# A change to a kernel

A Trainium2 kernel in raw Bass. Each change is traced through the code before it is run; then its result is given, and at the end why.

## The inputs

From the reference program:

~~~python
kernel_name = 'mk_metaformer_d1_conv_nchw512_r4_11ce72'
~~~

The reference program's inputs, by name, type and shape:

~~~text
x: float32 [4, 128, 16, 16]
L0_conv_gamma: float32 [128]
L0_conv_beta: float32 [128]
L0_conv_Wqkv: float32 [384, 128]
L0_conv_bqkv: float32 [384]
L0_conv_Wproj: float32 [128, 128]
L0_conv_bproj: float32 [128]
L0_ffn_qidx: int32 [128, 128]
L0_ffn_scales: float32 [1024]
L0_ffn_W: float32 [128, 128]
~~~

## The kernel

This version passes the check below. Lines that stand in the diff are not repeated here, as marked.

~~~python
from contextlib import ExitStack
import concourse.bass as bass
from concourse import mybir
ALU = mybir.AluOpType
ACT = mybir.ActivationFunctionType
AX_X = mybir.AxisListType.X
F32 = mybir.dt.float32
F32R = mybir.dt.float32r
I32 = mybir.dt.int32
NF4 = [-1.0, -0.6961928009986877, -0.5250730514526367, -0.39491748809814453, -0.28444138169288635,
       -0.18477343022823334, -0.09105003625154495, 0.0, 0.07958029955625534, 0.16093020141124725,
       0.24611230194568634, 0.33791524171829224, 0.44070982933044434, 0.5626170039176941,
       0.7229568362236023, 1.0]
NF4_BLOCK = 16
EPS_CHANNEL = 1e-6
EPS_ATTN = 1e-5
EPS_FFN = 1e-5
def metaformer_kernel(nc, x, gamma, beta, wqkv, bqkv, wproj, bproj, qidx, scales, wffn, out):
    B, C, HH, WW = x.shape
    T = HH * WW
    NH = 8
    D = C // NH
    P = 128
    NT = T // P
    TERMS = 4
    SROWS = TERMS * D
    MROWS = 2
# ... lines 28 to 39 stand in the diff
    col = lambda v: v.rearrange("(c a) -> c a", a=1)
    with ExitStack() as ctx:
        def sb(name, shape, dt=F32):
            return ctx.enter_context(nc.sbuf_tensor(name, shape, dt))
        def pb(name, shape):
            return ctx.enter_context(nc.psum_tensor(name, shape, F32))
        def sem(name):
            return ctx.enter_context(nc.semaphore(name))
        xs = sb("xs", [P, B, T])
# ... lines 49 to 65 stand in the diff
        st6 = sb("st6", [P, 2, B, NT, 6])
# ... lines 67 to 83 stand in the diff
        ot = sb("ot", [P, 2, T])
# ... lines 85 to 108 stand in the diff
        pe_s, ex_ok, pe_av, os_ok = sem("pe_s"), sem("ex_ok"), sem("pe_av"), sem("os_ok")
        pe_on, rden_ok, on_ok, pe_ot, ot_ok = (sem(n) for n in ("pe_on", "rden_ok", "on_ok", "pe_ot", "ot_ok"))
# ... lines 111 to 130 stand in the diff
                sp.wait_ge(res_ok, b + 1)
# ... lines 132 to 144 stand in the diff
                sp.dma_start(stk[SROWS:SROWS + MROWS, b, h0:h0 + GH, Q, :].bitcast(F32), mt[:, g % 2, :].bitcast(F32)).then_inc(m_in[g % 2], 16)
                if g == NGRP - 2:
                    store(0)
            for b in range(1, B):
                store(b)
# ... lines 150 to 208 stand in the diff
                act.activation(lnv[:, 0, b, :], mv[:, 0, b, :, 1], ACT.Ln, bias=eps1[:, 0:1], scale=1.0 + EPS_ATTN).then_inc(ln1, 1)
                act.wait_ge(ln1, b + 1)
                act.activation(rstd[:, 0, b, :], lnv[:, 0, b, :], ACT.Exp, scale=-0.5).then_inc(r1, 1)
            def affine(b):
# ... lines 213 to 279 stand in the diff
                for t in range(NT):
                    dve.wait_ge(bn, NT * b + t + 1)
                    dve.bn_aggr(mv[:, which, b, t, :], st6[:, which, b, t, :]).then_inc(mvs, 1)
# ... lines 283 to 390 stand in the diff
                pe.wait_ge(x_in[b], 16)
                for t in range(NT):
                    last = turn(front(b)[:, t * C:(t + 1) * C], xs[:, b, t * P:(t + 1) * P])
                last.then_inc(pe_xt, 1)
# ... lines 395 to 544 stand in the diff
_INS = ['x', 'L0_conv_gamma', 'L0_conv_beta', 'L0_conv_Wqkv', 'L0_conv_bqkv', 'L0_conv_Wproj', 'L0_conv_bproj',
        'L0_ffn_qidx', 'L0_ffn_scales', 'L0_ffn_W']
def kernel(**inputs):
    import numpy as _np
    import concourse.bacc as _bacc
    from concourse import mybir as _mybir
    from concourse.bass_utils import run_bass_kernel_spmd as _run
    nc = _bacc.Bacc("TRN2", target_bir_lowering=False, num_devices=1)
    arrays, args = {}, []
    for name in _INS:
        a = _np.ascontiguousarray(inputs[name])
        arrays[f"in_{name}_dram"] = a
        args.append(nc.dram_tensor(f"in_{name}_dram", a.shape, _mybir.dt.from_np(a.dtype), kind="ExternalInput").ap())
    shape = inputs['x'].shape
    out = nc.dram_tensor("out_0_dram", shape, _mybir.dt.float32, kind="ExternalOutput").ap()
    metaformer_kernel(nc, *args, out)
    r = _run(nc, [arrays], core_ids=[0])
    return r.results[0]["out_0_dram"]
~~~

## The check

Each version is built for the chip and then run in the instruction-level simulator with its race detector on. The run must end, and the outputs must be finite and agree with the reference within bounds. A version can fail by a data race, a semaphore race, a deadlock, NaN or inf, wrong values, a read of memory that it has not written, or a refusal by the build. The simulator fills memory that was never written with NaN and refuses most reads of bytes that still belong to an earlier tile.

## Change 1, to the kernel above

~~~diff
--- before.py
+++ after.py
@@ -28,12 +28,14 @@
     GH = 4
     NG = NH // GH
     NGRP = B * NG
-    UH = 2
-    NU = B * NH // UH
     NB = B * NH
-    LAG = 4
-    NE = 4
-    EW = UH * NT * T
+    NM, NX = 3, 2
+    EARLY = 2
+    LAG = 12
+    DVE_FROM = 2
+    MT_AT = 8
+    NM_STEP = 1
+    NE = 8
     assert C == P and NT == 2 and D == 16 and T == 256
     x_v = x.rearrange("b c h w -> b c (h w)")
     out_v = out.rearrange("b c h w -> b c (h w)")
@@ -49,17 +51,18 @@
         xb = sb("xb", [P, B, T])
         ident = sb("ident", [P, P])
         gcol, bcol, bpcol = sb("gcol", [P, 1]), sb("bcol", [P, 1]), sb("bpcol", [P, 1])
+        bvcol = sb("bvcol", [P, 1])
+        bpv = sb("bpv", [P, 1])
         bqk = sb("bqk", [P, 2])
-        bv = sb("bv", [P, NH, D])
         wqkv_n = sb("wqkv_n", [P, 3, C])
         wproj_n, wffn_n = sb("wproj_n", [P, C]), sb("wffn_n", [P, C])
         wqk_t = sb("wqk_t", [P, 2, D, NH])
         wv_t = sb("wv_t", [P, NH, D])
-        wproj_t, wffn_t = sb("wproj_t", [P, C]), sb("wffn_t", [P, C])
+        wx_t = sb("wx_t", [P, 2, C])
+        wproj_t, wffn_t = wx_t[:, 0, :], wx_t[:, 1, :]
         qidx_i, qidx_f = sb("qidx_i", [P, C], I32), sb("qidx_f", [P, C])
         scale_s = sb("scale_s", [P, C // NF4_BLOCK])
-        pick = sb("pick", [P, 2, C])
-        lora = sb("lora", [P, 2, C])
+        pick = sb("pick", [P, len(NF4), C])
         lora_s = sb("lora_s", [P, C // NF4_BLOCK, NF4_BLOCK])
         w2_t = sb("w2_t", [P, C])
         eps1, eps2 = sb("eps1", [P, 1]), sb("eps2", [P, 1])
@@ -67,17 +70,17 @@
         mv = sb("mv", [P, 2, B, NT, 2])
         lnv = sb("lnv", [P, 2, B, NT])
         rstd = sb("rstd", [P, 2, B, NT])
-        tn = sb("tn", [P, 2, NT, C])
-        tc = sb("tc", [P, 2, T])
+        tn = sb("tn", [P, B, NT, C])
+        tc = sb("tc", [P, B, T])
         KHI, KLO, QHI, QLO = range(4)
         hl = sb("hl", [P, B, 4, T], F32R)
         K, Q = 0, 1
-        stk = sb("stk", [SROWS + MROWS, B, NH, 2, T], F32R)
+        stk = sb("stk", [P, B, NH, 2, T], F32R)
         vp = sb("vp", [P, B, NT, NH, 32])
         mx = sb("mx", [P, 2, NT, GH])
         nm = sb("nm", [P, 2, NT, MROWS, GH], F32R)
         mt = sb("mt", [MROWS * GH, 2, T], F32R)
-        ex = sb("ex", [P, NE, UH, NT, T])
+        ex = sb("ex", [P, NE, NT, T])
         os_ = sb("os_", [P, 2, NG, T])
         rden = sb("rden", [P, 2, NT, NH])
         on = sb("on", [P, 2, NT, NH, D])
@@ -85,24 +88,27 @@
         t2n = sb("t2n", [P, 2, NT, C])
         t2c = sb("t2c", [P, 2, T])
         res = sb("res", [P, B, T])
-        SE = pb("SE", [P, 2, 2 * 512])
-        SM = pb("SM", [P, 2, 512])
+        SE = pb("SE", [P, NX, NT * T])
+        SM = pb("SM", [P, NM, NT * T])
         OB = pb("OB", [P, NG, T])
+        TA = pb("TA", [P, 512])
         TB = pb("TB", [P, 512])
         def front(b):
-            return SE[:, b // 2, (b % 2) * 512:(b % 2 + 1) * 512]
+            return (SE[:, 0, :], SE[:, 1, :], OB[:, :, :].rearrange("p g q -> p (g q)"), TA[:, :])[b]
+        def qk_bank(b):
+            return SM[:, b, :] if b < NM else TB[:, :]
         x_in = [sem(f"x_in{b}") for b in range(B)]
         wqkv_in, affine_in, bqk_in, bv_in = sem("wqkv_in"), sem("affine_in"), sem("bqk_in"), sem("bv_in")
         wproj_in, wffn_in, nf4_in, bproj_in = sem("wproj_in"), sem("wffn_in"), sem("nf4_in"), sem("bproj_in")
         ident_zero, ident_ok, eps_ok = sem("ident_zero"), sem("ident_ok"), sem("eps_ok")
-        ones_ok, vones_ok, xb_ok = sem("ones_ok"), sem("vones_ok"), sem("xb_ok")
+        fill_dve, fill_pool, pe_bpv, bpv_ok = sem("fill_dve"), sem("fill_pool"), sem("pe_bpv"), sem("bpv_ok")
+        vones_ok, xb_ok = sem("vones_ok"), sem("xb_ok")
         nf4_step, lora_ok = sem("nf4_step"), sem("lora_ok")
         pe_w, w_ok, pe_w2, w2_ok, pe_wx, wx_ok = (sem(n) for n in ("pe_w", "w_ok", "pe_w2", "w2_ok", "pe_wx", "wx_ok"))
         pe_xt, bn1, mv1, ln1, r1, tn_ok = (sem(n) for n in ("pe_xt", "bn1", "mv1", "ln1", "r1", "tn_ok"))
         pe_tc, tc_ok, pe_qk, hi_ok, lo_ok = (sem(n) for n in ("pe_tc", "tc_ok", "pe_qk", "hi_ok", "lo_ok"))
         pe_v, v_ok = sem("pe_v"), sem("v_ok")
-        stk_sp = [sem(f"stk_sp{b}") for b in range(B)]
-        stk_pool = [sem(f"stk_pool{b}") for b in range(B)]
+        stk_in = [sem(f"stk_in{b}") for b in range(B)]
         pe_max, max_ok, nmh_ok, nml_ok = sem("pe_max"), sem("max_ok"), sem("nmh_ok"), sem("nml_ok")
         pe_mt, mt_ok = sem("pe_mt"), sem("mt_ok")
         m_in = [sem("m_in0"), sem("m_in1")]
@@ -111,20 +117,48 @@
         pe_x1, bn2, mv2, ln2, r2, t2n_ok = (sem(n) for n in ("pe_x1", "bn2", "mv2", "ln2", "r2", "t2n_ok"))
         pe_t2, t2c_ok, pe_f, res_ok = (sem(n) for n in ("pe_t2", "t2c_ok", "pe_f", "res_ok"))
         stored = sem("stored")
-        def exp_unit(s):
-            return s - LAG if 0 <= s - LAG < NU else None
+        def max_head(s):
+            return s if s < NB else None
+        def exp_head(s):
+            return s - LAG if 0 <= s - LAG < NB else None
+        def group(s, first):
+            g, r = divmod(s - first, GH)
+            return g if r == 0 and 0 <= g < NGRP else None
+        def mt_group(s):
+            return group(s, MT_AT)
+        def nm_group(v, step):
+            return group(v, GH + NM_STEP * step)
         def av_group(s):
-            g, odd = divmod(s - LAG - 2, 2)
-            return g if not odd and 0 <= g < NGRP else None
-        def mt_group(s):
-            g, odd = divmod(s - 2, 2)
-            return g if not odd and 0 <= g < NGRP else None
-        def tail(s, k):
-            b, r = divmod(s - k - (LAG + 4), 2 * NG)
+            return group(s, LAG + GH + 1)
+        ON, OT, X1, LN2, T2, FFN = 1, 3, 5, 6, 8, 10
+        def tail(s, at):
+            b, r = divmod(s - at - (LAG + NH + 1), NH)
             return b if r == 0 and 0 <= b < B else None
-        STEPS = NU + LAG + 8
-        W2_STEP = LAG + 3
+        STEPS = NB + LAG + 1 + FFN + 1
+        W2_STEP = LAG + NH
         block = ctx.enter_context(nc.Block())
+        def keep_output(eng, copy, s):
+            g = av_group(s)
+            if g is not None and (g // NG >= DVE_FROM) == (eng is nc.vector):
+                b, gi = divmod(g, NG)
+                eng.wait_ge(pe_av, g + 1)
+                if b >= 2 and gi == 0:
+                    eng.wait_ge(pe_on, b - 1)
+                copy(os_[:, b % 2, gi, :], OB[:, gi, :]).then_inc(os_ok, 1)
+        def keep_ot(eng, copy, s):
+            b = tail(s, OT)
+            if b is not None and (b >= DVE_FROM) == (eng is nc.vector):
+                eng.wait_ge(pe_ot, b + 1)
+                if b >= 2:
+                    eng.wait_ge(pe_f, b - 1)
+                copy(ot[:, b % 2, :], TA[:, 0:T]).then_inc(ot_ok, 1)
+        def keep_t2(eng, copy, s):
+            b = tail(s, T2)
+            if b is not None and (b >= DVE_FROM) == (eng is nc.vector):
+                eng.wait_ge(pe_t2, b + 1)
+                if b >= 2:
+                    eng.wait_ge(pe_f, b - 1)
+                copy(t2c[:, b % 2, :], TB[:, 0:T]).then_inc(t2c_ok, 1)
         @block.sync
         def _(sp):
             def store(b):
@@ -132,13 +166,24 @@
                 sp.dma_start(out_v[b], res[:, b, :]).then_inc(stored, 16)
             sp.dma_start(xs[:, 0, :], x_v[0]).then_inc(x_in[0], 16)
             sp.dma_start(wqkv_n[:, :, :], wqkv.rearrange("(a p) c -> p a c", p=P)).then_inc(wqkv_in, 16)
-            for b in range(1, B):
-                sp.dma_start(xs[:, b, :], x_v[b]).then_inc(x_in[b], 16)
+            sp.dma_start(xs[:, 1, :], x_v[1]).then_inc(x_in[1], 16)
+            sp.dma_start(xs[:, 2, :], x_v[2]).then_inc(x_in[2], 16)
+            sp.dma_start(xs[:, 3, :], x_v[3]).then_inc(x_in[3], 16)
+            with nc.allow_non_contiguous_dma(reason="small vectors, one element per partition"):
+                for part in (1, 0):
+                    sp.dma_start(bqk[:, part:part + 1], bqkv.rearrange("(h p d a) -> p d h a", h=NH, p=3, a=1)[part]).then_inc(bqk_in, 16)
+            sp.dma_start(wproj_n[:, :], wproj).then_inc(wproj_in, 16)
+            sp.dma_start(wffn_n[:, :], wffn).then_inc(wffn_in, 16)
+            sp.dma_start(qidx_i[:, :], qidx).then_inc(nf4_in, 16)
+            sp.dma_start(scale_s[:, :], scales.rearrange("(o j) -> o j", o=P)).then_inc(nf4_in, 16)
             for b in range(B):
                 sp.wait_ge(hi_ok, 2 * b + 2)
-                sp.dma_start(stk[0:D, b, :, :, :].bitcast(F32), hl[:, b, KHI:QHI + 1:2, :].bitcast(F32)).then_inc(stk_sp[b], 16)
+                sp.dma_start(stk[0:D, b, :, :, :].bitcast(F32), hl[:, b, KHI:QHI + 1:2, :].bitcast(F32)).then_inc(stk_in[b], 16)
+                sp.wait_ge(lo_ok, 2 * b + 1)
+                sp.dma_start(stk[D:2 * D, b, :, :, :].bitcast(F32), hl[:, b, KLO:QHI + 1, :].bitcast(F32)).then_inc(stk_in[b], 16)
                 sp.wait_ge(lo_ok, 2 * b + 2)
-                sp.dma_start(stk[D:2 * D, b, :, :, :].bitcast(F32), hl[:, b, KLO:QHI + 1, :].bitcast(F32)).then_inc(stk_sp[b], 16)
+                sp.dma_start(stk[2 * D:3 * D, b, :, :, :].bitcast(F32), hl[:, b, KHI:QLO + 1:3, :].bitcast(F32)).then_inc(stk_in[b], 16)
+                sp.dma_start(stk[3 * D:4 * D, b, :, :, :].bitcast(F32), hl[:, b, KLO:QLO + 1:2, :].bitcast(F32)).then_inc(stk_in[b], 16)
             for g in range(NGRP):
                 b, h0 = g // NG, GH * (g % NG)
                 sp.wait_ge(mt_ok, g + 1)
@@ -150,59 +195,49 @@
             sp.wait_ge(stored, 16 * B)
         @block.gpsimd
         def _(pool):
-            with nc.allow_non_contiguous_dma(reason="small vector, one element per partition"):
-                for part in (0, 1):
-                    pool.dma_start(bqk[:, part:part + 1], bqkv.rearrange("(h p d a) -> p d h a", h=NH, p=3, a=1)[part]).then_inc(bqk_in, 16)
-                pool.dma_start(bpcol[:, :], col(bproj)).then_inc(bproj_in, 16)
             pool.memset(ident[:, :], 0.0).then_inc(ident_zero, 1)
             pool.wait_ge(ident_zero, 1)
             pool.affine_select(out=ident[:, :], in_=ident[:, :], compare_op=ALU.not_equal, fill=1.0, base=0,
                                pattern=[[-1, P]], channel_multiplier=1).then_inc(ident_ok, 1)
-            pool.dma_start(qidx_i[:, :], qidx).then_inc(nf4_in, 16)
-            pool.dma_start(scale_s[:, :], scales.rearrange("(o j) -> o j", o=P)).then_inc(nf4_in, 16)
+            def fill(b, part, value, n):
+                if n:
+                    pool.wait_ge(fill_pool, n)
+                pool.memset(stk[SROWS:P, b, :, part, :].bitcast(F32), value).then_inc(fill_pool, 1)
+            pool.wait_ge(ident_ok, 1)
+            fill(0, Q, 0.0, 0)
+            pool.wait_ge(fill_pool, 1)
             pool.memset(vp[:, :, :, :, D:32].rearrange("p b t h d -> p (b t h) d"), 1.0).then_inc(vones_ok, 1)
-            for b in range(B):
-                pool.wait_ge(hi_ok, 2 * b + 2)
-                pool.wait_ge(lo_ok, 2 * b + 2)
-                pool.dma_start(stk[2 * D:3 * D, b, :, :, :].bitcast(F32), hl[:, b, KHI:QLO + 1:3, :].bitcast(F32)).then_inc(stk_pool[b], 16)
-                pool.dma_start(stk[3 * D:4 * D, b, :, :, :].bitcast(F32), hl[:, b, KLO:QLO + 1:2, :].bitcast(F32)).then_inc(stk_pool[b], 16)
-                if b == 0:
-                    pool.wait_ge(vones_ok, 1)
-                    for c in range(B):
-                        if c:
-                            pool.wait_ge(ones_ok, c)
-                        pool.memset(stk[SROWS:SROWS + MROWS, c, :, K, :].bitcast(F32), 1.0).then_inc(ones_ok, 1)
-            pool.wait_ge(ones_ok, B)
+            with nc.allow_non_contiguous_dma(reason="small vectors, one element per partition"):
+                pool.dma_start(bvcol[:, :], bqkv.rearrange("(h p d a) -> p h d a", h=NH, p=3, a=1)[2]).then_inc(bv_in, 16)
+                pool.dma_start(bpcol[:, :], col(bproj)).then_inc(bproj_in, 16)
+            pool.wait_ge(vones_ok, 1)
+            for b in (1, 2):
+                fill(b, K, 1.0, 2 * b - 1)
+                fill(b, Q, 0.0, 2 * b)
+            pool.wait_ge(fill_pool, 5)
             pool.wait_ge(nf4_in, 32)
             pool.tensor_copy(qidx_f[:, :], qidx_i[:, :]).then_inc(nf4_step, 1)
             pool.wait_ge(nf4_step, 1)
-            n = 1
             for k, value in enumerate(NF4):
-                dst = lora[:, 0, :] if k == 0 else pick[:, k % 2, :]
-                pool.tensor_scalar(dst, qidx_f[:, :], float(k), value, ALU.is_equal, ALU.mult).then_inc(nf4_step, 1)
-                n += 1
+                pool.tensor_scalar(pick[:, k, :], qidx_f[:, :], float(k), value, ALU.is_equal, ALU.mult).then_inc(nf4_step, 1)
+            n, half = 1 + len(NF4), len(NF4) // 2
+            while half:
                 pool.wait_ge(nf4_step, n)
-                if k:
-                    pool.tensor_tensor(lora[:, k % 2, :], lora[:, (k - 1) % 2, :], dst, ALU.add).then_inc(nf4_step, 1)
-                    n += 1
-                    pool.wait_ge(nf4_step, n)
-            last = lora[:, (len(NF4) - 1) % 2, :].rearrange("o (j k) -> o j k", k=NF4_BLOCK)
-            pool.tensor_tensor(lora_s[:, :, :], last,
+                pool.tensor_tensor(pick[:, 0:half, :], pick[:, 0:half, :], pick[:, half:2 * half, :], ALU.add).then_inc(nf4_step, 1)
+                n, half = n + 1, half // 2
+            pool.wait_ge(nf4_step, n)
+            pool.tensor_tensor(lora_s[:, :, :], pick[:, 0, :].rearrange("o (j k) -> o j k", k=NF4_BLOCK),
                                scale_s[:, :].unsqueeze(2).to_broadcast([P, C // NF4_BLOCK, NF4_BLOCK]),
                                ALU.mult).then_inc(lora_ok, 1)
-            pool.wait_ge(bproj_in, 16)
-            for b in range(B):
-                pool.wait_ge(x_in[b], 16)
-                pool.tensor_scalar(xb[:, b, :], xs[:, b, :], bpcol[:, 0:1], None, ALU.add).then_inc(xb_ok, 1)
+            pool.wait_ge(lora_ok, 1)
+            fill(3, K, 1.0, 5)
+            fill(3, Q, 0.0, 6)
         @block.scalar
         def _(act):
+            act.preload_act_table_set("natural_log_exp_and_others")
             with nc.allow_non_contiguous_dma(reason="small vectors, one element per partition"):
                 act.dma_start(gcol[:, :], col(gamma)).then_inc(affine_in, 16)
                 act.dma_start(bcol[:, :], col(beta)).then_inc(affine_in, 16)
-            act.preload_act_table_set("natural_log_exp_and_others")
-            act.dma_start(bv[:, :, :], bqkv.rearrange("(h p d) -> p h d", h=NH, p=3)[2].partition_broadcast(P)).then_inc(bv_in, 16)
-            act.dma_start(wproj_n[:, :], wproj).then_inc(wproj_in, 16)
-            act.dma_start(wffn_n[:, :], wffn).then_inc(wffn_in, 16)
             act.wait_ge(eps_ok, 2)
             def norm1_rstd(b):
                 act.wait_ge(mv1, NT * (b + 1))
@@ -213,67 +248,74 @@
                 act.wait_ge(pe_tc, b + 1)
                 if b == 0:
                     act.wait_ge(affine_in, 32)
-                if b >= 2:
-                    act.wait_ge(pe_v, b - 1)
-                act.activation(tc[:, b % 2, :], front(b)[:, T:2 * T], ACT.Identity, bias=bcol[:, 0:1],
+                act.activation(tc[:, b, :], front(b)[:, T:2 * T], ACT.Identity, bias=bcol[:, 0:1],
                                scale=gcol[:, 0:1]).then_inc(tc_ok, 1)
             def split_hi(b):
                 act.wait_ge(pe_qk, b + 1)
                 if b == 0:
                     act.wait_ge(bqk_in, 32)
-                act.activation(hl[:, b, KHI, :], SM[:, b % 2, 0:T], ACT.Identity, bias=bqk[:, 1:2]).then_inc(hi_ok, 1)
-                act.activation(hl[:, b, QHI, :], SM[:, b % 2, T:2 * T], ACT.Identity, bias=bqk[:, 0:1]).then_inc(hi_ok, 1)
+                act.activation(hl[:, b, KHI, :], qk_bank(b)[:, 0:T], ACT.Identity, bias=bqk[:, 1:2]).then_inc(hi_ok, 1)
+                act.activation(hl[:, b, QHI, :], qk_bank(b)[:, T:2 * T], ACT.Identity, bias=bqk[:, 0:1]).then_inc(hi_ok, 1)
+            def keep_v(b):
+                act.wait_ge(pe_v, b + 1)
+                if b == 0:
+                    act.wait_ge(vones_ok, 1)
+                act.activation(vp[:, b, :, :, 0:D].rearrange("p t h d -> p (t h) d"),
+                               front(b)[:, 0:NT * C].rearrange("p (x d) -> p x d", d=D), ACT.Copy).then_inc(v_ok, 1)
             norm1_rstd(0)
             norm1_rstd(1)
             affine(0)
-            split_hi(0)
             norm1_rstd(2)
             affine(1)
-            split_hi(1)
+            split_hi(0)
             norm1_rstd(3)
             affine(2)
+            split_hi(1)
+            act.wait_ge(pe_wx, 1)
+            act.activation(wx_t[:, :, :].rearrange("c a o -> c (a o)"), TB[:, 0:2 * C], ACT.Copy).then_inc(wx_ok, 1)
+            affine(3)
+            keep_v(0)
             split_hi(2)
-            affine(3)
+            act.wait_ge(pe_bpv, 1)
+            act.wait_ge(bproj_in, 16)
+            act.activation(bpv[:, :], TB[:, 0:1], ACT.Identity, bias=bpcol[:, 0:1]).then_inc(bpv_ok, 1)
+            keep_v(1)
             split_hi(3)
-            act.wait_ge(pe_wx, 1)
-            act.activation(wproj_t[:, :], OB[:, 0, 0:C], ACT.Copy).then_inc(wx_ok, 1)
-            act.activation(wffn_t[:, :], OB[:, 0, C:2 * C], ACT.Copy).then_inc(wx_ok, 1)
+            keep_v(2)
+            keep_v(3)
+            act.wait_ge(bpv_ok, 1)
+            for b in range(B):
+                act.wait_ge(x_in[b], 16)
+                act.activation(xb[:, b, :], xs[:, b, :], ACT.Identity, bias=bpv[:, 0:1]).then_inc(xb_ok, 1)
+            copy = lambda dst, src: act.activation(dst, src, ACT.Copy)
             for s in range(STEPS):
-                u = exp_unit(s)
-                if u is not None:
-                    act.wait_ge(pe_s, u + 1)
-                    if u >= NE:
-                        act.wait_ge(pe_av, (u - NE) // 2 + 1)
-                    act.activation(ex[:, u % NE, :, :, :].rearrange("p h t q -> p (h t q)"), SE[:, u % 2, :], ACT.Exp,
-                                   scale=float(D) ** -0.5).then_inc(ex_ok, 1)
-                b = tail(s, 0)
-                if b is not None:
-                    act.wait_ge(pe_av, NG * (b + 1))
-                    if b >= 2:
-                        act.wait_ge(pe_on, b - 1)
-                    act.activation(os_[:, b % 2, :, :], OB[:, :, :], ACT.Copy).then_inc(os_ok, 1)
-                b = tail(s, 2)
-                if b is not None:
-                    act.wait_ge(pe_ot, b + 1)
-                    if b >= 2:
-                        act.wait_ge(pe_f, b - 1)
-                    act.activation(ot[:, b % 2, :], TB[:, 0:T], ACT.Copy).then_inc(ot_ok, 1)
-                b = tail(s, 3)
+                g = mt_group(s)
+                if g is not None:
+                    act.wait_ge(pe_mt, g + 1)
+                    if g >= 2:
+                        act.wait_ge(m_in[g % 2], 16 * (g // 2))
+                    act.activation(mt[:, g % 2, :], TA[0:MROWS * GH, 0:T], ACT.Copy).then_inc(mt_ok, 1)
+                b = tail(s, LN2)
                 if b is not None:
                     act.wait_ge(mv2, NT * (b + 1))
                     act.activation(lnv[:, 1, b, :], mv[:, 1, b, :, 1], ACT.Ln, bias=eps2[:, 0:1]).then_inc(ln2, 1)
                     act.wait_ge(ln2, b + 1)
                     act.activation(rstd[:, 1, b, :], lnv[:, 1, b, :], ACT.Exp, scale=-0.5).then_inc(r2, 1)
-                b = tail(s, 4)
-                if b is not None:
-                    act.wait_ge(pe_t2, b + 1)
-                    if b >= 2:
-                        act.wait_ge(pe_f, b - 1)
-                    act.activation(t2c[:, b % 2, :], TB[:, 0:T], ACT.Copy).then_inc(t2c_ok, 1)
+                v = exp_head(s)
+                if v is not None:
+                    act.wait_ge(pe_s, v + 1)
+                    if v >= NE:
+                        act.wait_ge(pe_av, (v - NE) // GH + 1)
+                    act.activation(ex[:, v % NE, :, :].rearrange("p t q -> p (t q)"), SE[:, v % NX, :], ACT.Exp,
+                                   scale=float(D) ** -0.5).then_inc(ex_ok, 1)
+                keep_output(act, copy, s)
+                keep_ot(act, copy, s)
+                keep_t2(act, copy, s)
         @block.vector
         def _(dve):
             dve.memset(eps1[:, :], EPS_ATTN * EPS_CHANNEL).then_inc(eps_ok, 1)
             dve.memset(eps2[:, :], EPS_FFN).then_inc(eps_ok, 1)
+            dve.memset(stk[SROWS:P, 0, :, K, :].bitcast(F32), 1.0).then_inc(fill_dve, 1)
             def stats(which, b, src, bn, mvs):
                 for t in range(NT):
                     dve.bn_stats(st6[:, which, b, t, :], src[:, t * C:(t + 1) * C]).then_inc(bn, 1)
@@ -283,108 +325,95 @@
             def normalize(which, b, dst, src, r, done):
                 dve.wait_ge(r, b + 1)
                 for t in range(NT):
-                    dve.tensor_scalar(dst[:, b % 2, t, :], src[:, t * C:(t + 1) * C], mv[:, which, b, t, 0:1],
+                    dve.tensor_scalar(dst[:, t, :], src[:, t * C:(t + 1) * C], mv[:, which, b, t, 0:1],
                                       rstd[:, which, b, t:t + 1], ALU.subtract, ALU.mult).then_inc(done, 1)
             def norm1_stats(b):
                 dve.wait_ge(pe_xt, b + 1)
                 stats(0, b, front(b), bn1, mv1)
             def norm1_apply(b):
-                if b >= 2:
-                    dve.wait_ge(pe_tc, b - 1)
-                normalize(0, b, tn, front(b), r1, tn_ok)
+                normalize(0, b, tn[:, b, :, :], front(b), r1, tn_ok)
             def split_lo(b):
                 dve.wait_ge(hi_ok, 2 * b + 2)
                 for i, (hi, lo) in enumerate(((KHI, KLO), (QHI, QLO))):
-                    dve.scalar_tensor_tensor(out=hl[:, b, lo, :], in0=SM[:, b % 2, i * T:(i + 1) * T],
+                    dve.scalar_tensor_tensor(out=hl[:, b, lo, :], in0=qk_bank(b)[:, i * T:(i + 1) * T],
                                              scalar=bqk[:, 1 - i:2 - i], in1=hl[:, b, hi, :].bitcast(F32),
                                              op0=ALU.add, op1=ALU.subtract).then_inc(lo_ok, 1)
-            def v_bias(b):
-                dve.wait_ge(pe_v, b + 1)
-                if b == 0:
-                    dve.wait_ge(bv_in, 16)
-                for t in range(NT):
-                    dve.tensor_tensor(vp[:, b, t, :, 0:D],
-                                      front(b)[:, t * C:(t + 1) * C].rearrange("p (h d) -> p h d", h=NH),
-                                      bv[:, :, :], ALU.add).then_inc(v_ok, 1)
-            def evac_mt(g):
-                dve.wait_ge(pe_mt, g + 1)
-                if g >= 2:
-                    dve.wait_ge(m_in[g % 2], 16 * (g // 2))
-                dve.tensor_copy(mt[:, g % 2, :], TB[0:MROWS * GH, 0:T]).then_inc(mt_ok, 1)
+            def maxima(s):
+                v = max_head(s)
+                if v is not None:
+                    g = v // GH
+                    dve.wait_ge(pe_max, v + 1)
+                    if g >= 2 and v % GH == 0:
+                        dve.wait_ge(nml_ok, g - 1)
+                    dve.tensor_reduce(mx[:, g % 2, :, v % GH], SM[:, v % NM, :].rearrange("p (t k) -> p t k", t=NT),
+                                      AX_X, ALU.max).then_inc(max_ok, 1)
+                g = nm_group(s, 0)
+                if g is not None:
+                    dve.wait_ge(max_ok, GH * (g + 1))
+                    if g >= 2:
+                        dve.wait_ge(pe_mt, g - 1)
+                    dve.tensor_scalar(nm[:, g % 2, :, 0, :], mx[:, g % 2, :, :], -1.0, None, ALU.mult).then_inc(nmh_ok, 1)
+                g = nm_group(s, 1)
+                if g is not None:
+                    dve.wait_ge(nmh_ok, g + 1)
+                    dve.scalar_tensor_tensor(out=nm[:, g % 2, :, 1, :], in0=mx[:, g % 2, :, :], scalar=-1.0,
+                                             in1=nm[:, g % 2, :, 0, :].bitcast(F32),
+                                             op0=ALU.mult, op1=ALU.subtract).then_inc(nml_ok, 1)
             norm1_stats(0)
             dve.wait_ge(pe_w, 1)
             wt = TB[:, 0:3 * C].rearrange("c (h p d) -> c p d h", h=NH, p=3)
             dve.tensor_copy(wqk_t[:, :, :, :], wt[:, 0:2]).then_inc(w_ok, 1)
+            norm1_stats(1)
+            norm1_apply(0)
             dve.tensor_copy(wv_t[:, :, :], TB[:, 0:3 * C].rearrange("c (h p d) -> c p h d", h=NH, p=3)[:, 2]).then_inc(w_ok, 1)
-            norm1_apply(0)
-            norm1_stats(1)
+            norm1_stats(2)
             norm1_apply(1)
+            norm1_stats(3)
+            norm1_apply(2)
             split_lo(0)
-            norm1_stats(2)
-            norm1_apply(2)
-            v_bias(0)
+            norm1_apply(3)
             split_lo(1)
-            norm1_stats(3)
-            norm1_apply(3)
-            v_bias(1)
             split_lo(2)
-            v_bias(2)
+            for s in range(EARLY):
+                maxima(s)
             split_lo(3)
-            v_bias(3)
             for s in range(STEPS):
-                for v in (2 * s, 2 * s + 1):
-                    if v >= NB:
-                        break
-                    g = v // GH
-                    dve.wait_ge(pe_max, v + 1)
-                    if g >= 2 and v % GH == 0:
-                        dve.wait_ge(nml_ok, g - 1)
-                    dve.tensor_reduce(mx[:, g % 2, :, v % GH], SM[:, v % 2, :].rearrange("p (t k) -> p t k", t=NT),
-                                      AX_X, ALU.max).then_inc(max_ok, 1)
-                    if v % GH == GH - 1:
-                        dve.wait_ge(max_ok, v + 1)
-                        if g >= 2:
-                            dve.wait_ge(pe_mt, g - 1)
-                        m = mx[:, g % 2, :, :]
-                        hi, lo = nm[:, g % 2, :, 0, :], nm[:, g % 2, :, 1, :]
-                        dve.tensor_scalar(hi, m, -1.0, None, ALU.mult).then_inc(nmh_ok, 1)
-                        dve.wait_ge(nmh_ok, g + 1)
-                        dve.scalar_tensor_tensor(out=lo, in0=m, scalar=-1.0, in1=hi.bitcast(F32),
-                                                 op0=ALU.mult, op1=ALU.subtract).then_inc(nml_ok, 1)
-                    if v % 2 == 0 and mt_group(s) is not None:
-                        evac_mt(mt_group(s))
-                if 2 * s >= NB and mt_group(s) is not None:
-                    evac_mt(mt_group(s))
+                if s >= EARLY:
+                    maxima(s)
                 if s == W2_STEP:
                     dve.wait_ge(pe_w2, 1)
                     dve.tensor_copy(w2_t[:, :], TB[:, 0:C]).then_inc(w2_ok, 1)
-                b = tail(s, 5)
+                keep_output(dve, dve.tensor_copy, s)
+                keep_ot(dve, dve.tensor_copy, s)
+                keep_t2(dve, dve.tensor_copy, s)
+                b = tail(s, FFN)
                 if b is not None:
                     dve.wait_ge(pe_f, b + 1)
                     dve.wait_ge(xb_ok, b + 1)
                     dve.tensor_tensor(res[:, b, :], TB[:, 0:T], xb[:, b, :], ALU.add).then_inc(res_ok, 1)
-                b = tail(s, 1)
-                if b is not None:
-                    o = TB[:, :].rearrange("p (t h e) -> p t h e", t=NT, h=NH)
+                b = tail(s, ON)
+                if b is not None:
+                    o = TA[:, :].rearrange("p (x e) -> p x e", e=32)
+                    den = rden[:, b % 2, :, :].rearrange("p t h -> p (t h)")
                     dve.wait_ge(pe_on, b + 1)
-                    dve.reciprocal(rden[:, b % 2, :, :], o[:, :, :, D]).then_inc(rden_ok, 1)
+                    dve.reciprocal(den, o[:, :, D]).then_inc(rden_ok, 1)
                     dve.wait_ge(rden_ok, b + 1)
-                    for t in range(NT):
-                        dve.tensor_tensor(on[:, b % 2, t, :, :], o[:, t, :, 0:D],
-                                          rden[:, b % 2, t, :].unsqueeze(2).to_broadcast([P, NH, D]),
-                                          ALU.mult).then_inc(on_ok, 1)
-                b = tail(s, 3)
+                    dve.tensor_tensor(on[:, b % 2, :, :, :].rearrange("p t h d -> p (t h) d"), o[:, :, 0:D],
+                                      den.unsqueeze(2).to_broadcast([P, NT * NH, D]), ALU.mult).then_inc(on_ok, 1)
+                b = tail(s, X1)
                 if b is not None:
                     dve.wait_ge(pe_x1, b + 1)
                     stats(1, b, TB, bn2, mv2)
-                    normalize(1, b, t2n, TB, r2, t2n_ok)
+                b = tail(s, LN2)
+                if b is not None:
+                    normalize(1, b, t2n[:, b % 2, :, :], TB, r2, t2n_ok)
         @block.tensor
         def _(pe):
-            free_tb = []
-            def take_tb(sem_, value):
-                if free_tb:
-                    pe.wait_ge(*free_tb.pop())
-                free_tb.append((sem_, value))
+            free = {}
+            def take(bank, sem_, value):
+                if bank.name in free:
+                    pe.wait_ge(*free[bank.name])
+                free[bank.name] = (sem_, value)
             def turn(dst, src):
                 return pe.transpose(dst, src, ident[:, :])
             def x_turn(b):
@@ -395,150 +424,163 @@
             def t_turn(b):
                 pe.wait_ge(tn_ok, NT * (b + 1))
                 for t in range(NT):
-                    last = turn(front(b)[:, T + t * P:T + (t + 1) * P], tn[:, b % 2, t, :])
+                    last = turn(front(b)[:, T + t * P:T + (t + 1) * P], tn[:, b, t, :])
                 last.then_inc(pe_tc, 1)
             def project(b):
                 pe.wait_ge(tc_ok, b + 1)
                 if b == 0:
                     pe.wait_ge(w_ok, 2)
-                if b >= 2:
-                    pe.wait_ge(lo_ok, 2 * (b - 1))
+                if b == NM:
+                    take(TB, lo_ok, 2 * B)
                 for i, part in enumerate((1, 0)):
-                    last = pe.matmul(SM[:, b % 2, i * T:(i + 1) * T],
-                                     wqk_t[:, part, :, :].rearrange("c d h -> c (d h)"), tc[:, b % 2, :],
+                    last = pe.matmul(qk_bank(b)[:, i * T:(i + 1) * T],
+                                     wqk_t[:, part, :, :].rearrange("c d h -> c (d h)"), tc[:, b, :],
                                      start=True, stop=True)
                 last.then_inc(pe_qk, 1)
-                for t in range(NT):
-                    last = pe.matmul(front(b)[:, t * C:(t + 1) * C], tc[:, b % 2, t * P:(t + 1) * P],
+            def values_of(b):
+                for t in range(NT):
+                    last = pe.matmul(front(b)[:, t * C:(t + 1) * C], tc[:, b, t * P:(t + 1) * P],
                                      wv_t[:, :, :].rearrange("c h d -> c (h d)"), start=True, stop=True)
                 last.then_inc(pe_v, 1)
+            def keep_warm(n, dst):
+                for _ in range(n):
+                    turn(dst, ident[:, :])
+            def max_scores(v):
+                b, h = divmod(v, NH)
+                if v < NM:
+                    pe.wait_ge(lo_ok, 2 * (v + 1))
+                else:
+                    pe.wait_ge(max_ok, v - NM + 1)
+                if h == 0:
+                    pe.wait_ge(stk_in[b], 16 * TERMS)
+                    pe.wait_ge(fill_dve, 1)
+                    pe.wait_ge(fill_pool, 2 * b + 1)
+                for t in range(NT):
+                    last = pe.matmul(SM[:, v % NM, t * T:(t + 1) * T], stk[:, b, h, Q, t * P:(t + 1) * P],
+                                     stk[:, b, h, K, :], start=True, stop=True)
+                last.then_inc(pe_max, 1)
             pe.wait_ge(ident_ok, 1)
+            keep_warm(9, SM[:, 2, 0:P])
             x_turn(0)
             pe.wait_ge(wqkv_in, 16)
-            take_tb(w_ok, 2)
+            take(TB, w_ok, 2)
             for a in range(3):
                 last = turn(TB[:, a * C:(a + 1) * C], wqkv_n[:, a, :])
             last.then_inc(pe_w, 1)
             x_turn(1)
+            keep_warm(3, SM[:, 2, 0:P])
+            x_turn(2)
             t_turn(0)
-            x_turn(2)
+            keep_warm(1, SM[:, 2, 0:P])
             x_turn(3)
             project(0)
             t_turn(1)
+            values_of(0)
             project(1)
             t_turn(2)
-            project(2)
-            t_turn(3)
-            project(3)
             pe.wait_ge(wproj_in, 16)
             pe.wait_ge(wffn_in, 16)
-            turn(OB[:, 0, 0:C], wproj_n[:, :])
-            turn(OB[:, 0, C:2 * C], wffn_n[:, :]).then_inc(pe_wx, 1)
-            def max_scores(v):
+            take(TB, wx_ok, 1)
+            turn(TB[:, 0:C], wproj_n[:, :])
+            turn(TB[:, C:2 * C], wffn_n[:, :]).then_inc(pe_wx, 1)
+            project(2)
+            values_of(1)
+            t_turn(3)
+            pe.wait_ge(wx_ok, 1)
+            pe.wait_ge(bv_in, 16)
+            take(TB, bpv_ok, 1)
+            pe.matmul(TB[:, 0:1], wproj_t, bvcol[:, 0:1], start=True, stop=True).then_inc(pe_bpv, 1)
+            max_scores(0)
+            project(3)
+            max_scores(1)
+            values_of(2)
+            values_of(3)
+            def exp_scores(v):
                 b, h = divmod(v, NH)
-                if v < 2:
-                    pe.wait_ge(lo_ok, 2 * B)
+                if v < NX:
+                    pe.wait_ge(v_ok, v + 1)
                 else:
-                    pe.wait_ge(max_ok, v - 1)
-                if h == 0:
-                    pe.wait_ge(stk_sp[b], 32)
-                    pe.wait_ge(stk_pool[b], 32)
-                for t in range(NT):
-                    last = pe.matmul(SM[:, v % 2, t * T:(t + 1) * T], stk[0:SROWS, b, h, Q, t * P:(t + 1) * P],
-                                     stk[0:SROWS, b, h, K, :], start=True, stop=True)
-                last.then_inc(pe_max, 1)
-            def exp_scores(u):
-                b, h0 = divmod(UH * u, NH)
-                if u < 2:
-                    pe.wait_ge(v_ok, 2 * NT * (u + 1))
-                else:
-                    pe.wait_ge(ex_ok, u - 1)
-                if u == 0:
-                    pe.wait_ge(ones_ok, B)
-                g = UH * u // GH
-                pe.wait_ge(m_in[g % 2], 16 * (g // 2 + 1))
-                for i in range(UH):
-                    for t in range(NT):
-                        last = pe.matmul(SE[:, u % 2, (i * NT + t) * T:(i * NT + t + 1) * T],
-                                         stk[:, b, h0 + i, K, t * P:(t + 1) * P], stk[:, b, h0 + i, Q, :],
-                                         start=True, stop=True)
+                    pe.wait_ge(ex_ok, v - NX + 1)
+                if v % GH == 0:
+                    g = v // GH
+                    pe.wait_ge(m_in[g % 2], 16 * (g // 2 + 1))
+                for t in range(NT):
+                    last = pe.matmul(SE[:, v % NX, t * T:(t + 1) * T], stk[:, b, h, K, t * P:(t + 1) * P],
+                                     stk[:, b, h, Q, :], start=True, stop=True)
                 last.then_inc(pe_s, 1)
             def values(g):
                 b, gi = divmod(g, NG)
-                pe.wait_ge(ex_ok, 2 * g + 2)
+                pe.wait_ge(ex_ok, GH * (g + 1))
                 if g == 0:
-                    pe.wait_ge(vones_ok, 1)
-                    pe.wait_ge(v_ok, NT * B)
-                    pe.wait_ge(wx_ok, 2)
-                if gi == 0 and b:
-                    pe.wait_ge(os_ok, b)
+                    pe.wait_ge(v_ok, B)
+                if b:
+                    pe.wait_ge(os_ok, g - 1)
                 for t in range(NT):
                     for i in range(GH):
-                        u = 2 * g + i // UH
                         last = pe.matmul(OB[32 * i:32 * i + 32, gi, :], vp[:, b, t, GH * gi + i, :],
-                                         ex[:, u % NE, i % UH, t, :], start=(t == 0), stop=(t == NT - 1))
+                                         ex[:, (GH * g + i) % NE, t, :], start=(t == 0), stop=(t == NT - 1))
                 last.then_inc(pe_av, 1)
             for s in range(STEPS):
-                if 2 * s < NB:
-                    max_scores(2 * s)
                 g = mt_group(s)
                 if g is not None:
                     pe.wait_ge(nml_ok, g + 1)
-                    take_tb(mt_ok, g + 1)
+                    take(TA, mt_ok, g + 1)
                     for t in range(NT):
-                        last = turn(TB[0:MROWS * GH, t * P:(t + 1) * P],
+                        last = turn(TA[0:MROWS * GH, t * P:(t + 1) * P],
                                     nm[:, g % 2, t, :, :].rearrange("p s h -> p (s h)").bitcast(F32))
                     last.then_inc(pe_mt, 1)
-                if 2 * s < NB:
-                    max_scores(2 * s + 1)
-                if exp_unit(s) is not None:
-                    exp_scores(exp_unit(s))
+                if s >= EARLY and max_head(s) is not None:
+                    max_scores(max_head(s))
+                if s < LAG:
+                    keep_warm(1, OB[:, 1, 0:P])
+                if exp_head(s) is not None:
+                    exp_scores(exp_head(s))
                 if av_group(s) is not None:
                     values(av_group(s))
                 if s == W2_STEP:
                     pe.wait_ge(lora_ok, 1)
-                    take_tb(w2_ok, 1)
-                    pe.matmul(TB[:, 0:C], lora_s[:, :, :].rearrange("o j k -> o (j k)"), wffn_t[:, :],
+                    take(TB, w2_ok, 1)
+                    pe.matmul(TB[:, 0:C], lora_s[:, :, :].rearrange("o j k -> o (j k)"), wffn_t,
                               start=True, stop=True).then_inc(pe_w2, 1)
-                b = tail(s, 5)
+                b = tail(s, FFN)
                 if b is not None:
                     pe.wait_ge(t2c_ok, b + 1)
                     if b == 0:
                         pe.wait_ge(w2_ok, 1)
-                    take_tb(res_ok, b + 1)
+                    take(TB, res_ok, b + 1)
                     pe.matmul(TB[:, 0:T], w2_t[:, :], t2c[:, b % 2, :], start=True, stop=False)
-                    pe.matmul(TB[:, 0:T], wproj_t[:, :], ot[:, b % 2, :], start=False, stop=True).then_inc(pe_f, 1)
-                b = tail(s, 1)
-                if b is not None:
-                    pe.wait_ge(os_ok, b + 1)
-                    take_tb(on_ok, NT * (b + 1))
+                    pe.matmul(TB[:, 0:T], wproj_t, ot[:, b % 2, :], start=False, stop=True).then_inc(pe_f, 1)
+                b = tail(s, ON)
+                if b is not None:
+                    pe.wait_ge(os_ok, NG * (b + 1))
+                    take(TA, on_ok, b + 1)
                     for t in range(NT):
                         for gi in range(NG):
-                            last = turn(TB[:, (t * NG + gi) * P:(t * NG + gi + 1) * P],
+                            last = turn(TA[:, (t * NG + gi) * P:(t * NG + gi + 1) * P],
                                         os_[:, b % 2, gi, t * P:(t + 1) * P])
                     last.then_inc(pe_on, 1)
-                b = tail(s, 2)
-                if b is not None:
-                    pe.wait_ge(on_ok, NT * (b + 1))
-                    take_tb(ot_ok, b + 1)
+                b = tail(s, OT)
+                if b is not None:
+                    pe.wait_ge(on_ok, b + 1)
+                    take(TA, ot_ok, b + 1)
                     for t in range(NT):
-                        last = turn(TB[:, t * P:(t + 1) * P], on[:, b % 2, t, :, :].rearrange("p h d -> p (h d)"))
+                        last = turn(TA[:, t * P:(t + 1) * P], on[:, b % 2, t, :, :].rearrange("p h d -> p (h d)"))
                     last.then_inc(pe_ot, 1)
-                b = tail(s, 3)
+                b = tail(s, X1)
                 if b is not None:
                     pe.wait_ge(ot_ok, b + 1)
                     pe.wait_ge(xb_ok, b + 1)
-                    take_tb(t2n_ok, NT * (b + 1))
+                    take(TB, t2n_ok, NT * (b + 1))
                     for t in range(NT):
-                        pe.matmul(TB[:, t * C:(t + 1) * C], ot[:, b % 2, t * P:(t + 1) * P], wproj_t[:, :],
-                                  start=True, stop=False)
-                        last = pe.matmul(TB[:, t * C:(t + 1) * C], xb[:, b, t * P:(t + 1) * P], ident[:, :],
+                        pe.matmul(TB[:, t * C:(t + 1) * C], xb[:, b, t * P:(t + 1) * P], ident[:, :],
+                                  is_transpose=True, start=True, stop=False)
+                        last = pe.matmul(TB[:, t * C:(t + 1) * C], ot[:, b % 2, t * P:(t + 1) * P], wproj_t,
                                          start=False, stop=True)
                     last.then_inc(pe_x1, 1)
-                b = tail(s, 4)
+                b = tail(s, T2)
                 if b is not None:
                     pe.wait_ge(t2n_ok, NT * (b + 1))
-                    take_tb(t2c_ok, b + 1)
+                    take(TB, t2c_ok, b + 1)
                     for t in range(NT):
                         last = turn(TB[:, t * P:(t + 1) * P], t2n[:, b % 2, t, :])
                     last.then_inc(pe_t2, 1)
~~~

### Trace

1. The diff in order.
- Constants: the `UH`/`NU` pairs go, and `NM, NX = 3, 2`, `EARLY = 2`, `LAG = 12`, `MT_AT = 8`, `NE = 8` come in. With B=4: NB=32, NGRP=8, NG=2.
- SBUF: `stk` grows to 128 partitions, `tn` and `tc` get a slot per b, `pick` gets 16 slots, and `bvcol`, `bpv`, `wx_t` are new.
- PSUM: SE is 2 banks, SM 3, OB 1, TA 1, TB 1, which makes 8. `front(b)` is SE0, SE1, OB, TA. `qk_bank(b)` is SM0..2, TB.
- Semaphores: `fill_dve`, `fill_pool`, `pe_bpv`, `bpv_ok`, `stk_in[b]`. Helpers `keep_output`, `keep_ot`, `keep_t2` split between ACT and DVE.
- SP: loads reordered, four stack DMAs per b. Pool: fills, NF4 tree. ACT: `keep_v`, the `wx` copy, bpv, xb, mt copies. DVE: `maxima`. PE: `take` per bank, `keep_warm`, `values_of`, early `max_scores`, full-height score matmuls, X1 beginning with an fp32 transpose.

2. Are all 128 rows of `stk` written before they are read? Rows 0..63 come from four DMAs, and PE waits `stk_in[b], 16 * TERMS` = 64, the full total. Rows 64..127: `fill_dve` covers K of b=0. `fill_pool` is 1 after (0,Q), 3 after b=1, 5 after b=2, 7 after b=3, and `2 * b + 1` asks for 1, 3, 5, 7. The m rows are written for group g only after `mt_ok`, which follows `pe_mt`, `nml_ok` and every max score of that group. K=1 against Q=0 adds nothing beforehand, and afterwards only rows 64 and 65 count. Closed.

3. Can the prologue deadlock? The longest chain: `t_turn(3)` needs tn_ok 8. DVE reaches `norm1_apply(3)` after `split_lo(0)`, which needs hi_ok 2. ACT gives that after `affine(1)`, which needs pe_tc 2 from `t_turn(1)`, and that stands before `project(1)`. `max_scores(0)` needs lo_ok 2 and the b=0 stack, none of which depends on `project(3)`. `project(3)` waits bpv_ok through `take(TB, lo_ok, 2 * B)`. ACT issues bpv after `split_hi(2)`, which needs pe_qk 3 from `project(2)`, already issued. No cycle.

4. SM rotation. Heads 0, 1, 2 wait lo_ok 2, 4, 6, the release of the same QK bank. Head 3 waits max_ok 1, and head 31 waits max_ok 29 for head 28 in bank 1. Closed.

5. `ex` rotation. Head 8 reuses slot 0 and waits pe_av 1; head 31 waits (31-8)//4+1 = 6, which covers head 23 in slot 7. Closed by `act.wait_ge(pe_av, (v - NE) // GH + 1)`.

6. `os_ok` is incremented by two engines. Could group 4's DVE copy stand in for group 3's ACT copy? ON for b=1 falls at s=30 and waits os_ok 4, before `values(4)` at s=33 makes pe_av 5. All four ACT copies have therefore landed first. `ot_ok` and `t2c_ok` change hands the same way, behind X1 and FFN of b=1. Closed.

7. The value bias. Softmax weights sum to one, so `bpv = Wproj bv + bproj` in xb matches adding bv to v. X1 begins with an fp32 transpose, `start=True`. The Trainium skill's PSUM page says an fp32 transpose did set the written bits, so the following matmul adds. Closed.

8. TA changes owner. Its first owner is `front(3)`: `values_of(3)` writes TA[:,0:256] and signals pe_v 4. The reader is ACT `keep_v(3)`, which signals v_ok 4. The next writer is `mt_group(8)` = 0 at s=8, writing `TA[0:MROWS * GH, ...]` columns 0..255, the same bytes on partitions 0..7. Does PE wait for v_ok there? `take(TA, mt_ok, g + 1)` only waits if "TA" is already in `free`. Every earlier `take` names TB, so this one emits no wait.

9. Does another chain reach it? PE waits nml_ok 1 at s=8. DVE makes it at s=5, after `split_lo(3)`, whose strongest ACT wait is hi_ok 8. ACT makes hi_ok 8 in `split_hi(3)`, and `keep_v(2)`, `keep_v(3)` stand after it in ACT's program. The head waits are lo_ok, max_ok, stk_in and fills, and none comes from an ACT instruction after `split_hi(3)`. The first v_ok wait on PE is in `exp_scores(0)` at s=12, for v_ok 1, and v_ok 4 is first asked for in `values(0)` at s=17. So the transpose into TA and ACT's read of TA are unordered.

10. The OB bank. `OB` is [128, 2, 256] fp32, 2048 bytes per partition, one bank. `keep_v(2)` reads columns 0..255 of it. At s=0 PE issues `keep_warm(1, OB[:, 1, 0:P])`, columns 256..383, straight after `values_of(3)`, with no v_ok wait. Before that PE waited only for tc_ok, lo_ok, bpv_ok and the stack, all issued ahead of `keep_v(2)`. The bytes are disjoint, but the Trainium skill's PSUM page says that a TensorE write and a ScalarE read on the same bank and quadrant collide even at disjoint columns.

11. The same shape recurs later. `values(1)` at s=21 writes OB[:,1,:] with no os_ok wait since b=0, while `keep_output` for group 0 may still read OB[:,0,:] in that bank. `values(2)` waits os_ok 1 and leaves group 1's read of OB open.

12. Other TA and TB use. mt at s=24 waits on_ok 1 through `free`, and OT at s=24 then waits mt_ok 5. ACT copies mt before `keep_ot`, the same order. TB goes wx_ok, bpv_ok, lo_ok 8, w2_ok, then t2n_ok, t2c_ok, res_ok in turn. These hold.

13. Weighing. The arithmetic, counts and absence of deadlock hold. The first fault in program order is the unordered warm-up write into OB's bank beside `keep_v(2)`. The byte-level one is the missing v_ok wait before the first mt transpose into TA, which is absent on every schedule even if ACT normally finishes long before. A race detector that goes by semaphore order should report one of these. What could save the version is a detector that ignores bank sharing and judges TA by elapsed time. The forecast is a data race.

Verdict before the run: it fails with a data race (chance of passing: 17 in 100).

### Result

The version failed with a data race.

~~~text
PsumBankConflict: PSUM bank conflict (core 0): Activation READ(OB) and the earlier PE WRITE(OB) both use PSUM bank 5, partitions 0-31, and nothing orders them: the earlier instruction is PE instruction #66 and engine Activation is only synchronized with PE instructions through #53.
Prior Instruction I-739 :  PE Matmult out=[dt.float32@OB_set+256:[[512, 128], [1, 128]]] in=[dt.float32@ident_set:[[128, 128], [1, 128]], dt.float32@ident_set:[[128, 128], [1, 128]]] start_tensor_calc=True stop_tensor_calc=True is_transpose=True tile_size=(128, 128) tile_position=(0, 0) 
Current Instruction I-228 : ACT Activation wait:S[pe_v]>=3 out=[dt.float32@vp_set+1024:[[2048, 128], [32, 16], [1, 16]]] in=[dt.float32@OB_set:[[512, 128], [1, 256]], 0, 1, 0] func=ActivationFunctionType.Copy  update:S[v_ok]++1
~~~

## Trying a fix

Step 10 found this: PE #66 is the `keep_warm` write at `OB_set+256`, and I-228 is `keep_v(2)`, updating `v_ok`; PSUM bank 5 is `OB`. One `v_ok` wait also closes steps 8 and 9. Step 11 needs `os_ok` at `g`.

~~~diff
--- before.py
+++ after.py
@@ -496,4 +496,5 @@
             values_of(2)
             values_of(3)
+            pe.wait_ge(v_ok, B)
             def exp_scores(v):
                 b, h = divmod(v, NH)
@@ -514,6 +515,6 @@
                 if g == 0:
                     pe.wait_ge(v_ok, B)
-                if b:
-                    pe.wait_ge(os_ok, g - 1)
+                if g:
+                    pe.wait_ge(os_ok, g)
                 for t in range(NT):
                     for i in range(GH):
~~~

`v_ok` reaches 4 only after ACT has read `OB` and `TA`; everything `keep_v(3)` needs is issued before the new wait. Each `values(g)` now follows all earlier `OB` copies, which stand four steps back, so no cycle appears. A count of `os_ok` still cannot be filled early by DVE. The remaining risk is a later fault the first message hid, such as the accumulation after the transpose in X1. A pass is likely. Chance of passing: 85 in 100.

The patched version passed the check.

The run confirms that the version passes the check; it was not run on a chip. `pe.wait_ge(v_ok, B)` cures the `OB` fault. By the code, it also orders the `TA` write, but no run tested either hunk alone. It orders more than needed: `OB` needs `v_ok` 3 at s=0 and `TA` needs 4 by s=8, so overlap with `keep_v(3)` is given up. "Step 11 needs `os_ok` at `g`" is false: other waits already gave that order.

## Why change 1 failed

The deciding rule is in the Trainium skill's PSUM page: a TensorE write and a ScalarE read in one bank and quadrant need an order even at disjoint columns. Before the change, `front(b)` lay in `SE` only, and `values(0)` waited for `wx_ok` before its first write to `OB`.

A chip would be harmed when the accesses overlap: that page gives a `PSUM_COLLISION` error and wrong data for the reader.

The trace in hindsight. Step 10 decided it; it names the warm-up of s=0, where counting PE's matmuls and transposes puts the reported one at s=4, after `max_scores(4)`. Its "waited only for tc_ok, lo_ok, bpv_ok and the stack" is short: PE also waited on `wx_ok`, `fill_dve` and `fill_pool`, among others, but none follows `keep_v(2)`.

Step 11 is false in "may still be reading OB[:,0,:]" and "leaves group 1's read of OB open". `values(1)` waits `ex_ok` 8 and `values(2)` `ex_ok` 12, which ACT's in-order queue gives after those copies. Its "The same shape recurs later" is false too. `values(5)` and `values(7)` waited only for `os_ok` 4 and 6 while DVE copies groups 4 and 6, but they also wait for `ex_ok` 24 and 32. ACT issues those exponentials (s=35 and s=43) after waiting for `mv2` 4 and 6, which DVE gives at s=34 and s=42, behind its copies of s=33 and s=41. For `values(6)`, ON of b=2 has already made PE wait for `os_ok` 6 at s=38. The patched version makes this order direct with `pe.wait_ge(os_ok, g)`.

The TA race of steps 8 and 9 stands in the failing version's code, though no run reported it.

To carry over. When warm-up or filler matmuls are aimed at a PSUM bank that an earlier stage also used, check that the write is ordered, directly or through other waits, after every earlier read of that bank in the quadrants written, whatever columns were read. When copies move to another engine, recheck which waits had ordered them through the old engine's queue.
